# A change to a kernel

A Trainium2 kernel in raw Bass. Each change is traced through the code before it is run; then its result is given, and at the end why.

## The inputs

From the reference program:

~~~python
kernel_name = 'mk_cond_resid_d2_seqx_r2_7f5997'
_drawn_inputs = setup_inputs
def setup_inputs(seed: int=0):
    np.random.seed(seed)
    _w = jnp.asarray
    def _rec_inputs():
        import jax
        import jax.numpy as jnp
        _rk = jax.random.key(seed)
        x = -0.000125 + 0.9999 * jax.random.normal(jax.random.fold_in(_rk, 1), (8, 512, 512), jnp.float32)
        _lenS = 512 - jax.random.randint(jax.random.fold_in(_rk, 7), (8,), 0, max(1, 512 // 4) + 1, jnp.int32)
        _lenS2 = 512 - jax.random.randint(jax.random.fold_in(_rk, 8), (8,), 0, max(1, 512 // 4) + 1, jnp.int32)
        cond_1024 = 0.00513981 + 1.0024 * jax.random.normal(jax.random.fold_in(_rk, 11), (8, 512), jnp.float32)
        return (x, cond_1024)
    x, cond_1024 = _rec_inputs()
    def _L0_cond_setup():
        import jax, jax.numpy as jnp
        import numpy as np
        IN_FEATURES = 512
        OUT_FEATURES = 512
        BATCH = 32
        SEQ = 512
        EPS = 1e-08
        key = jax.random.key(seed)
        k1, k2, k3 = jax.random.split(key, 3)
        Efou = jax.random.normal(k1, (BATCH, SEQ, IN_FEATURES), dtype=jnp.float32)
        y = jax.random.normal(k2, (BATCH, IN_FEATURES), dtype=jnp.float32)
        weight = jax.random.normal(k3, (IN_FEATURES, OUT_FEATURES), dtype=jnp.float32)
        return {'Efou': Efou, 'y': y, 'weight': weight}
    _L0_cond_all = _L0_cond_setup()
    _L0_cond_in = {k: v for k, v in _L0_cond_all.items() if k in ('weight',)}
    del _L0_cond_all
    def _L1_cond_setup():
        import jax, jax.numpy as jnp
        import numpy as np
        EPS = 1e-08
        key = jax.random.key(seed)
        ks = jax.random.split(key, 8)
        B, S, D, H = (8, 1024, 512, 512)
        scale = 1.0 / np.sqrt(D)
        return {'input_seq': jax.random.normal(ks[0], (B, S, D), dtype=jnp.float32), 'initial_hidden': jax.random.normal(ks[1], (B, H), dtype=jnp.float32), 'W_f': jax.random.normal(ks[2], (H, D), dtype=jnp.float32) * scale, 'b_f': jnp.zeros((H,), dtype=jnp.float32), 'W_i': jax.random.normal(ks[3], (H, D), dtype=jnp.float32) * scale, 'b_i': jnp.zeros((H,), dtype=jnp.float32), 'W_h': jax.random.normal(ks[4], (H, D), dtype=jnp.float32) * scale, 'b_h': jnp.zeros((H,), dtype=jnp.float32)}
    _L1_cond_all = _L1_cond_setup()
    _L1_cond_in = {k: v for k, v in _L1_cond_all.items() if k in ('W_f', 'b_f', 'W_i', 'b_i', 'W_h', 'b_h')}
    del _L1_cond_all
    return {'x': x, 'cond_1024': cond_1024, 'L0_cond_weight': _L0_cond_in['weight'], 'L1_cond_W_f': _L1_cond_in['W_f'], 'L1_cond_b_f': _L1_cond_in['b_f'], 'L1_cond_W_i': _L1_cond_in['W_i'], 'L1_cond_b_i': _L1_cond_in['b_i'], 'L1_cond_W_h': _L1_cond_in['W_h'], 'L1_cond_b_h': _L1_cond_in['b_h']}
def setup_inputs(seed=0):
    import zlib
    import numpy as np
    out = dict(_drawn_inputs(seed))
    spreads = {'L1_cond_b_f': (0.0, 0.8), 'L1_cond_b_i': (0.0, 0.8), 'L1_cond_b_h': (0.0, 0.8)}
    factors = {'L1_cond_W_f': 6.228, 'L1_cond_W_i': 7.557, 'L1_cond_W_h': 4.47}
    for name, (base, spread) in spreads.items():
        noise = np.random.default_rng([zlib.crc32(name.encode()), seed]).standard_normal(out[name].shape)
        drawn = base * np.exp(spread * noise) if base else spread * noise
        out[name] = jnp.asarray(drawn.astype(out[name].dtype))
    for name, factor in factors.items():
        out[name] = (out[name] * factor).astype(out[name].dtype)
    return out
~~~

## The kernel

This version passes the check below. Lines that stand in the diff are not repeated here, as marked.

~~~python
from contextlib import ExitStack
import numpy as np
import concourse.bass as bass
from concourse import mybir
F32 = mybir.dt.float32
F32R = mybir.dt.float32r
ALU = mybir.AluOpType
ACT = mybir.ActivationFunctionType
P = 128
B, S, D = 8, 512, 512
KT = D // P
TU = 2
UNITS = B * KT // TU
GATES = 3
LAYER_EPS = 1e-8
GATE_EPS = 1e-8
Y_SCALE = float(np.float32(1.0) / np.sqrt(np.float32(D)))
LN_EXP_SET = "natural_log_exp_and_others"
def build(nc, x_d, y_d, bias_d, w_d, out_d):
    with ExitStack() as ctx:
        def sbuf(name, shape, dt=F32):
            return ctx.enter_context(nc.sbuf_tensor(name, shape, dt))
        def bank(name):
            return ctx.enter_context(nc.psum_tensor(name, [P, S], F32))
        def sem(name):
            return ctx.enter_context(nc.semaphore(name))
        w_hi = [sbuf(f"w_hi{m}", [P, KT, D], F32R) for m in range(1 + GATES)]
        w_lo = [sbuf(f"w_lo{m}", [P, KT, D], F32R) for m in range(1 + GATES)]
        y = sbuf("y", [P, KT, B])
# ... lines 30 to 35 stand in the diff
        demod = sbuf("demod", [P, KT, B])
        x_in = [sbuf(f"x_in{p}", [P, KT, S]) for p in range(2)]
        xs_hi = [sbuf(f"xs_hi{p}", [P, KT, S], F32R) for p in range(2)]
        xs_lo = [sbuf(f"xs_lo{p}", [P, KT, S], F32R) for p in range(2)]
        x1 = [sbuf(f"x1_{p}", [P, KT, S]) for p in range(2)]
        x1_hi = [sbuf(f"x1_hi{p}", [P, KT, S], F32R) for p in range(2)]
        x1_lo = [sbuf(f"x1_lo{p}", [P, KT, S], F32R) for p in range(2)]
        work = sbuf("work", [P, 2, 5, TU, S])
        forget = [work[:, p, 0] for p in range(2)]
        value = [work[:, p, 1] for p in range(2)]
# ... lines 46 to 65 stand in the diff
        w_hi_done = sem("w_hi_done")
        w_lo_done = sem("w_lo_done")
        xs_hi_done = sem("xs_hi_done")
        xs_lo_done = sem("xs_lo_done")
        layer0_mm = sem("layer0_mm")
        x1_done = sem("x1_done")
        x1_hi_done = sem("x1_hi_done")
        x1_lo_done = sem("x1_lo_done")
        gate_mm = [sem(f"gate_mm{g}") for g in range(GATES)]
        sig_f_done = sem("sig_f_done")
        sig_i_done = sem("sig_i_done")
        gsum_done = sem("gsum_done")
        cand_done = sem("cand_done")
        ln_done = sem("ln_done")
        seed_done = sem("seed_done")
        newton_done = sem("newton_done")
        recip_done = sem("recip_done")
        fnorm_done = sem("fnorm_done")
        info_done = sem("info_done")
        ret_done = sem("ret_done")
        suffix_done = sem("suffix_done")
# ... lines 87 to 186 stand in the diff
            def split_w(m):
                act.wait_ge(w_loaded[m], 16)
                act.activation(w_hi[m][:], stage[m], ACT.Copy).then_inc(w_hi_done, 1)
            def sigmoids(b, ht, v):
                n = KT * b + ht
                for g, (dst, done) in enumerate(((forget[v], sig_f_done), (value[v], sig_i_done))):
                    act.wait_ge(gate_mm[g], n + 1)
                    act.activation(dst[:, ht % TU, :], gate_ps[g][ht % 2][:], ACT.Sigmoid,
                                   bias=bias[:, g, ht:ht + 1]).then_inc(done, 1)
            def recip_seed(u, v):
                act.preload_act_table_set(LN_EXP_SET)
                act.wait_ge(gsum_done, TU * u + TU)
                act.activation(seed[v], gsum[v], ACT.Ln).then_inc(ln_done, 1)
                act.wait_ge(ln_done, u + 1)
# ... lines 201 to 276 stand in the diff
                dve.wait_ge(x1_hi_done, KT * b + ht + 1)
                dve.tensor_tensor(x1_lo[q][:, ht, :], x1[q][:, ht, :], x1_hi[q][:, ht, :].bitcast(F32),
                                  ALU.subtract).then_inc(x1_lo_done, 1)
            def gate_sum(b, ht, v):
                t = ht % TU
# ... lines 282 to 302 stand in the diff
                dve.wait_ge(ret_done, u + 1)
                for t in range(TU):
                    dve.tensor_tensor_scan(forget[v][:, t, ::-1], ret[v][:, t, ::-1],
                                           ret[v][:, t, ::-1], 1.0, ALU.mult, ALU.bypass)\
                        .then_inc(suffix_done, 1)
            def scaled_info(u, v):
# ... lines 309 to 430 stand in the diff
    from concourse.bass_utils import run_bass_kernel_spmd
    def tiled(a):
        return np.asarray(a).reshape(KT, P, -1).transpose(1, 0, 2)
    arrays = {
        "x": np.ascontiguousarray(np.asarray(x).reshape(B, S, KT, P).transpose(0, 3, 2, 1)),
        "y": np.ascontiguousarray(tiled(np.asarray(cond_1024).T)),
        "bias": np.ascontiguousarray(np.stack(
            [np.asarray(v).reshape(KT, P).T for v in (L1_cond_b_f, L1_cond_b_i, L1_cond_b_h)], axis=1)),
        "w": np.ascontiguousarray(np.stack(
            [tiled(L0_cond_weight)] + [tiled(np.asarray(w).T) for w in (L1_cond_W_f, L1_cond_W_i, L1_cond_W_h)])),
    }
    nc = bacc.Bacc("TRN2", target_bir_lowering=False, num_devices=1)
    aps = {n: nc.dram_tensor("in_" + n, a.shape, F32, kind="ExternalInput").ap() for n, a in arrays.items()}
    out = nc.dram_tensor("out", (B, P, KT, S), F32, kind="ExternalOutput").ap()
    build(nc, aps["x"], aps["y"], aps["bias"], aps["w"], out)
    r = run_bass_kernel_spmd(nc, [{"in_" + n: a for n, a in arrays.items()}], core_ids=[0])
    return np.ascontiguousarray(r.results[0]["out"].transpose(0, 3, 2, 1)).reshape(B, S, D)
~~~

## The check

Each version is built for the chip and then run in the instruction-level simulator with its race detector on. The run must end, and the outputs must be finite and agree with the reference within bounds. A version can fail by a data race, a semaphore race, a deadlock, NaN or inf, wrong values, a read of memory that it has not written, or a refusal by the build. The simulator fills memory that was never written with NaN and refuses most reads of bytes that still belong to an earlier tile.

## Change 1, to the kernel above

~~~diff
--- before.py
+++ after.py
@@ -30,6 +30,7 @@
         bias = sbuf("bias", [P, GATES, KT])
         ys = sbuf("ys", [P, KT, B])
         ys_sq = sbuf("ys_sq", [P, KT, B])
+        ys_sq_parts = sbuf("ys_sq_parts", [P, KT, 2, B], F32R)
         demod_sum = sbuf("demod_sum", [P, KT, B])
         demod_root = sbuf("demod_root", [P, KT, B])
         demod_seed = sbuf("demod_seed", [P, KT, B])
@@ -46,20 +47,28 @@
         gsum = [work[:, p, 2] for p in range(2)]
         seed = [work[:, p, 3] for p in range(2)]
         ret = [work[:, p, 4] for p in range(2)]
-        stage = [x1[0][:], work[:, 0, 0:4].rearrange("p a t s -> p (a t) s")[:, 0:4],
-                 work[:, 0, 0:4].rearrange("p a t s -> p (a t) s")[:, 4:8],
-                 work[:, 1, 0:4].rearrange("p a t s -> p (a t) s")[:, 0:4]]
-        w0_sq = x1[1]
+        even, odd = (work[:, p, 0:4].rearrange("p a t s -> p (a t) s") for p in range(2))
+        stage = [x1[0][:], even[:, 0:KT], even[:, KT:2 * KT], odd[:, 0:KT]]
+        w0_sq, w0_sq_hi, w0_sq_lo = x1[1], x1_hi[1], x1_lo[1]
         layer0_ps = [bank(f"layer0_ps{i}") for i in range(2)]
         gate_ps = [[bank(f"gate_ps{g}_{i}") for i in range(2)] for g in range(GATES)]
-        demod_ps = layer0_ps[1]
+        demod_ps = gate_ps[2][0]
+        early_ps = {(0, 0): layer0_ps[0], (0, 1): layer0_ps[1], (0, 2): gate_ps[0][0],
+                    (0, 3): gate_ps[1][0], (1, 0): gate_ps[0][1], (1, 1): gate_ps[1][1]}
+        late_cand_ps = [gate_ps[2][0], gate_ps[2][1], layer0_ps[0], layer0_ps[1]]
         y_loaded = sem("y_loaded")
         bias_loaded = sem("bias_loaded")
+        w0_loaded = [sem(f"w0_loaded{kt}") for kt in range(KT)]
         w_loaded = [sem(f"w_loaded{m}") for m in range(1 + GATES)]
+        x0_loaded = [sem(f"x0_loaded{kt}") for kt in range(KT)]
         x_loaded = [sem(f"x_loaded{p}") for p in range(2)]
         out_stored = [sem(f"out_stored{p}") for p in range(2)]
+        tail_stored = sem("tail_stored")
         ys_done = sem("ys_done")
+        w0_hi_done = sem("w0_hi_done")
+        w0_lo_done = sem("w0_lo_done")
         w0_sq_done = sem("w0_sq_done")
+        w0_sq_lo_done = sem("w0_sq_lo_done")
         demod_mm = sem("demod_mm")
         demod_step = sem("demod_step")
         root_done = sem("root_done")
@@ -87,100 +96,148 @@
         scaled_done = sem("scaled_done")
         prefix_done = sem("prefix_done")
         cumsum_done = sem("cumsum_done")
-        hidden_done = sem("hidden_done")
-        out_done = sem("out_done")
+        prefix_added = sem("prefix_added")
+        cumsum_added = sem("cumsum_added")
+        tail_scale_done = sem("tail_scale_done")
+        tail_scaled_done = sem("tail_scaled_done")
+        tail_cumsum_done = sem("tail_cumsum_done")
+        tail_out_done = sem("tail_out_done")
         UNIT_ORDER = [[("gates", 0), ("layer0", 0), ("gates", 1), ("layer0", 1)],
                       [("gates", 2), ("layer0", 2), ("layer0", 3), ("gates", 3)]]
+        FIRST_ORDER = [[("gates", 0), ("gates", 1)], UNIT_ORDER[1]]
+        TAIL_ORDER = [[("gates", 0), ("gates", 1)], [("gates", 2), ("gates", 3)]]
+        LAST = B - 1
         block = ctx.enter_context(nc.Block())
         @block.sync
         def _(sp):
-            def load_x(b, q):
-                sp.dma_start(x_in[q][:], x_d[b]).then_inc(x_loaded[q], 16)
             def reload_x(b, q):
                 sp.wait_ge(x1_done, KT * (b - 2) + KT)
-                load_x(b, q)
+                sp.dma_start(x_in[q][:], x_d[b]).then_inc(x_loaded[q], 16)
             def store(u, b, q, h):
-                sp.wait_ge(out_done, u + 1)
+                sp.wait_ge(cumsum_added, 16 * (u + 1))
                 sp.dma_start(out_d[b, :, TU * h:TU * h + TU, :],
                              x1[q][:, TU * h:TU * h + TU, :]).then_inc(out_stored[h], 16)
-            sp.dma_start(y[:], y_d).then_inc(y_loaded, 16)
-            sp.dma_start(stage[0], w_d[0]).then_inc(w_loaded[0], 16)
-            load_x(0, 0)
+            for kt in range(KT):
+                sp.dma_start(stage[0][:, kt, :], w_d[0, :, kt, :]).then_inc(w0_loaded[kt], 16)
+            sp.dma_start(x_in[1][:], x_d[1]).then_inc(x_loaded[1], 16)
             for m in (1, 2, 3):
                 sp.dma_start(stage[m], w_d[m]).then_inc(w_loaded[m], 16)
             sp.dma_start(bias[:], bias_d).then_inc(bias_loaded, 16)
-            load_x(1, 1)
             reload_x(2, 0)
             with sp.Fori(0, 2) as j:
                 for q in range(2):
                     for h in range(2):
                         store(4 * j + 2 * q + h, 2 * j + q, q, h)
                     reload_x(2 * j + 3 + q, 1 - q)
-            for b in range(4, B):
+            for b in range(4, LAST):
                 for h in range(2):
                     store(2 * b + h, b, b % 2, h)
                 if b == 4:
                     reload_x(7, 1)
+            for ht in range(KT):
+                sp.wait_ge(tail_out_done, ht + 1)
+                sp.dma_start(out_d[LAST, :, ht, :], x1[LAST % 2][:, ht, :]).then_inc(tail_stored, 16)
             for h in range(2):
-                sp.wait_ge(out_stored[h], 16 * B)
+                sp.wait_ge(out_stored[h], 16 * LAST)
+            sp.wait_ge(tail_stored, 16 * KT)
+        @block.gpsimd
+        def _(pool):
+            def add(addend, done, u, q, h):
+                pool.dma_start(x1[q][:, TU * h:TU * h + TU, :], addend, accum_op=ALU.add)\
+                    .then_inc(done, 16)
+            def hidden(u, q, h):
+                pool.wait_ge(prefix_done, TU * u + TU)
+                add(ret[h], prefix_added, u, q, h)
+                pool.wait_ge(cumsum_done, TU * u + TU)
+                pool.wait_ge(prefix_added, 16 * (u + 1))
+                add(value[h], cumsum_added, u, q, h)
+            with pool.Fori(0, 3) as j:
+                for k in range(4):
+                    hidden(4 * j + k, k // 2, k % 2)
+            for k in range(2):
+                hidden(12 + k, 0, k)
+            for k in range(2):
+                pool.wait_ge(prefix_done, TU * (14 + k) + TU)
+                add(ret[k], prefix_added, 14 + k, 1, k)
         @block.tensor
         def _(pe):
-            def split_product(ps, m, ht, x_hi, x_lo, ready, base):
+            def product(ps, m, ht, kt, x_hi, x_lo):
                 cols = slice(ht * P, ht * P + P)
+                pe.matmul(ps[:], w_hi[m][:, kt, cols], x_hi[:, kt, :], start=kt == 0, stop=False)
+                pe.matmul(ps[:], w_lo[m][:, kt, cols], x_hi[:, kt, :], start=False, stop=False)
+                return pe.matmul(ps[:], w_hi[m][:, kt, cols], x_lo[:, kt, :], start=False,
+                                 stop=kt == KT - 1)
+            def layer0(b, q, ht, ps=None):
+                n = KT * b + ht
+                if ps is None:
+                    ps = layer0_ps[ht % 2]
+                    pe.wait_ge(x1_done, n - 1)
                 for kt in range(KT):
-                    if ready is not None:
-                        pe.wait_ge(ready, base + kt + 1)
-                    pe.matmul(ps[:], w_hi[m][:, kt, cols], x_hi[:, kt, :], start=kt == 0, stop=False)
-                    pe.matmul(ps[:], w_lo[m][:, kt, cols], x_hi[:, kt, :], start=False, stop=False)
-                    last = pe.matmul(ps[:], w_hi[m][:, kt, cols], x_lo[:, kt, :], start=False,
-                                     stop=kt == KT - 1)
-                return last
-            def layer0(b, q, ht, first):
-                n = KT * b + ht
-                if not first or ht >= 2:
-                    pe.wait_ge(x1_done, n - 1)
-                split_product(layer0_ps[ht % 2], 0, ht, xs_hi[q], xs_lo[q],
-                              xs_lo_done if ht == 0 else None, KT * b).then_inc(layer0_mm, 1)
+                    if ht == 0:
+                        pe.wait_ge(xs_lo_done, KT * b + kt + 1)
+                    last = product(ps, 0, ht, kt, xs_hi[q], xs_lo[q])
+                last.then_inc(layer0_mm, 1)
+            def gate(g, b, q, ht, ps):
+                for kt in range(KT):
+                    if ht == 0 and g == 0:
+                        pe.wait_ge(x1_lo_done, KT * b + kt + 1)
+                    last = product(ps, 1 + g, ht, kt, x1_hi[q], x1_lo[q])
+                last.then_inc(gate_mm[g], 1)
+            def bank_read(g, n):
+                pe.wait_ge((sig_f_done, sig_i_done, cand_done)[g], n - 1)
             def gates(b, q, ht, first):
-                n = KT * b + ht
                 for g in range(GATES):
                     if first and ht == 0:
-                        pe.wait_ge(w_lo_done, 2 + g)
-                    if not first or ht >= 2:
-                        pe.wait_ge((sig_f_done, sig_i_done, cand_done)[g], n - 1)
-                    split_product(gate_ps[g][ht % 2], 1 + g, ht, x1_hi[q], x1_lo[q],
-                                  x1_lo_done if ht == 0 and g == 0 else None, KT * b)\
-                        .then_inc(gate_mm[g], 1)
-            def phase(b, q, first=False, last=False):
+                        pe.wait_ge(w_lo_done, 1 + g)
+                    if first and ht < 2:
+                        pe.wait_ge(x1_done, KT + 2 * ht)
+                    else:
+                        bank_read(g, KT * b + ht)
+                    gate(g, b, q, ht, gate_ps[g][ht % 2])
+            def phase(b, q, order=UNIT_ORDER, first=False):
                 for h in range(2):
-                    for what, ht in UNIT_ORDER[h]:
+                    for what, ht in order[h]:
                         if what == "gates":
                             gates(b, q, ht, first)
-                        elif not last:
-                            layer0(b + 1, 1 - q, ht, False)
-            pe.wait_ge(ys_done, 2)
-            pe.wait_ge(w0_sq_done, 1)
-            for ht in range(KT):
+                        else:
+                            layer0(b + 1, 1 - q, ht)
+            for kt in range(KT):
+                pe.wait_ge(w0_lo_done, kt + 1)
+                pe.wait_ge(xs_lo_done, kt + 1)
+                for ht in range(KT):
+                    last = product(early_ps[0, ht], 0, ht, kt, xs_hi[0], xs_lo[0])
+                    if kt == KT - 1:
+                        last.then_inc(layer0_mm, 1)
+            pe.wait_ge(ys_done, 4)
+            pe.wait_ge(w0_sq_lo_done, 1)
+            for ht in range(KT):
+                cols = slice(ht * P, ht * P + P)
+                c = 2 * B * ht
                 for kt in range(KT):
-                    last = pe.matmul(demod_ps[:, ht * B:ht * B + B], w0_sq[:, kt, ht * P:ht * P + P],
-                                     ys_sq[:, kt, :], start=kt == 0, stop=kt == KT - 1)
+                    pe.matmul(demod_ps[:, c:c + 2 * B], w0_sq_hi[:, kt, cols],
+                              ys_sq_parts[:, kt].rearrange("p a b -> p (a b)"), start=kt == 0, stop=False)
+                    last = pe.matmul(demod_ps[:, c:c + B], w0_sq_lo[:, kt, cols],
+                                     ys_sq_parts[:, kt, 0, :], start=False, stop=kt == KT - 1)
             last.then_inc(demod_mm, 1)
-            pe.wait_ge(w_lo_done, 1)
-            for ht in range(KT):
-                if ht == 1:
-                    pe.wait_ge(demod_step, 1)
-                layer0(0, 0, ht, True)
-            phase(0, 0, first=True)
+            for ht in range(2):
+                layer0(1, 1, ht, early_ps[1, ht])
+            phase(0, 0, FIRST_ORDER, first=True)
             with pe.Fori(0, 3) as j:
                 phase(2 * j + 1, 1)
                 phase(2 * j + 2, 0)
-            phase(B - 1, 1, last=True)
+            for ht in range(KT):
+                for g in range(2):
+                    bank_read(g, KT * LAST + ht)
+                    gate(g, LAST, LAST % 2, ht, gate_ps[g][ht % 2])
+            for ht in range(KT):
+                if ht < 2:
+                    bank_read(2, KT * LAST + ht)
+                gate(2, LAST, LAST % 2, ht, late_cand_ps[ht])
         @block.scalar
         def _(act):
-            def split_x(b, q):
-                for kt in range(KT):
-                    act.activation(xs_hi[q][:, kt, :], x_in[q][:, kt, :], ACT.Copy,
-                                   scale=ys[:, kt, bass.ds(b, 1)]).then_inc(xs_hi_done, 1)
+            def split_x_tile(b, q, kt):
+                act.activation(xs_hi[q][:, kt, :], x_in[q][:, kt, :], ACT.Copy,
+                               scale=ys[:, kt, bass.ds(b, 1)]).then_inc(xs_hi_done, 1)
             def split_x1(b, q, ht):
                 act.wait_ge(x1_done, KT * b + ht + 1)
                 act.activation(x1_hi[q][:, ht, :], x1[q][:, ht, :], ACT.Copy).then_inc(x1_hi_done, 1)
@@ -201,76 +258,79 @@
                 act.activation(seed[v], seed[v], ACT.Exp, scale=-1.0).then_inc(seed_done, 1)
             def retention(u, v):
                 act.wait_ge(fnorm_done, u + 1)
-                act.activation(ret[v], forget[v], ACT.Copy, bias=GATE_EPS, scale=-1.0)\
-                    .then_inc(ret_done, 1)
-            def step(u, b, q, h, load_next, split=None, has_front=True, has_layer0=True, free=True):
-                v = (2 * q + h + 1) % 2
+                act.activation(ret[v], forget[v], ACT.Copy, bias=GATE_EPS).then_inc(ret_done, 1)
+            def step(u, b, q, h, split=None, order=UNIT_ORDER, has_layer0=True, free=True):
+                v = 1 - h
                 if split is not None:
-                    sb, sq, index = split
-                    act.wait_ge(x_loaded[sq], 16 * (index + 1))
+                    sb, sq, loads = split
+                    act.wait_ge(x_loaded[sq], 16 * loads)
                     act.wait_ge(layer0_mm, KT * (sb - 2) + KT)
-                    split_x(sb, sq)
+                    for kt in range(KT):
+                        split_x_tile(sb, sq, kt)
                 recip_seed(u, v)
-                if not has_front:
-                    retention(u, v)
-                    return
                 if free:
-                    act.wait_ge(out_done, u)
-                for k, (what, ht) in enumerate(UNIT_ORDER[h]):
+                    act.wait_ge(cumsum_added, 16 * u)
+                for k, (what, ht) in enumerate(order[h]):
                     if what == "gates":
-                        sigmoids(b, ht, 1 - v)
+                        sigmoids(b, ht, h)
                     elif has_layer0:
                         split_x1(b + 1, 1 - q, ht)
                     if k == 0:
                         retention(u, v)
-            act.wait_ge(w_loaded[0], 16)
+            act.dma_start(y[:], y_d).then_inc(y_loaded, 16)
+            for kt in range(KT):
+                act.dma_start(x_in[0][:, kt, :], x_d[0, :, kt, :]).then_inc(x0_loaded[kt], 16)
+            act.preload_act_table_set("sqrt_and_others")
+            for kt in range(KT):
+                act.wait_ge(w0_loaded[kt], 16)
+                act.activation(w_hi[0][:, kt, :], stage[0][:, kt, :], ACT.Copy).then_inc(w0_hi_done, 1)
+                if kt == 0:
+                    act.wait_ge(ys_done, 1)
+                act.wait_ge(x0_loaded[kt], 16)
+                split_x_tile(0, 0, kt)
             act.activation(w0_sq[:], stage[0], ACT.Square).then_inc(w0_sq_done, 1)
-            split_w(0)
-            act.wait_ge(ys_done, 1)
-            act.wait_ge(x_loaded[0], 16)
-            split_x(0, 0)
-            act.wait_ge(demod_step, 1)
+            act.wait_ge(w0_sq_done, 1)
+            act.activation(w0_sq_hi[:], w0_sq[:], ACT.Copy).then_inc(w0_sq_done, 1)
+            act.wait_ge(x_loaded[1], 16)
+            for kt in range(KT):
+                split_x_tile(1, 1, kt)
+            split_w(1)
+            act.wait_ge(demod_step, 2)
             act.activation(demod_root[:], demod_sum[:], ACT.Sqrt).then_inc(root_done, 1)
-            split_w(1)
-            split_x1(0, 0, 0)
-            split_x1(0, 0, 1)
             split_w(2)
-            split_x1(0, 0, 2)
-            split_x1(0, 0, 3)
+            for ht in range(KT):
+                split_x1(0, 0, ht)
             split_w(3)
-            act.wait_ge(x_loaded[1], 16)
-            split_x(1, 1)
+            for ht in range(2):
+                split_x1(1, 1, ht)
             act.wait_ge(bias_loaded, 16)
-            for what, ht in UNIT_ORDER[0]:
-                if what == "gates":
-                    sigmoids(0, ht, 0)
-                else:
-                    split_x1(1, 1, ht)
-            step(0, 0, 0, 1, False, free=False)
+            for ht in range(2):
+                sigmoids(0, ht, 0)
+            step(0, 0, 0, 1, free=False)
             with act.Fori(0, 3) as j:
                 for k in range(1, 5):
-                    u = 4 * j + k
                     front = k + 1
-                    split = (2 * j + (k - 1) // 2 + 2, (k - 1) // 2 % 2, j + 1) if k % 2 else None
-                    step(u, 2 * j + front // 2, front // 2 % 2, front % 2, False, split)
-            step(13, 7, 1, 0, False, has_layer0=False)
-            step(14, 7, 1, 1, False, has_layer0=False)
-            step(15, None, 1, 0, False, has_front=False)
+                    q = (k - 1) // 2
+                    split = (2 * j + q + 2, q, j + 1 + q) if k % 2 else None
+                    step(4 * j + k, 2 * j + front // 2, front // 2 % 2, front % 2, split)
+            for u in (13, 14):
+                step(u, LAST, 1, u - 13, order=TAIL_ORDER, has_layer0=False)
+            recip_seed(15, 1)
+            retention(15, 1)
         @block.vector
         def _(dve):
-            def split_x(b, q):
-                for kt in range(KT):
-                    dve.wait_ge(xs_hi_done, KT * b + kt + 1)
-                    dve.scalar_tensor_tensor(xs_lo[q][:, kt, :], x_in[q][:, kt, :],
-                                             ys[:, kt, bass.ds(b, 1)], xs_hi[q][:, kt, :].bitcast(F32),
-                                             ALU.mult, ALU.subtract).then_inc(xs_lo_done, 1)
+            def split_x_tile(b, q, kt):
+                dve.wait_ge(xs_hi_done, KT * b + kt + 1)
+                dve.scalar_tensor_tensor(xs_lo[q][:, kt, :], x_in[q][:, kt, :],
+                                         ys[:, kt, bass.ds(b, 1)], xs_hi[q][:, kt, :].bitcast(F32),
+                                         ALU.mult, ALU.subtract).then_inc(xs_lo_done, 1)
             def split_w(m):
-                dve.wait_ge(w_hi_done, m + 1)
+                dve.wait_ge(w_hi_done, m)
                 dve.tensor_tensor(w_lo[m][:], stage[m], w_hi[m][:].bitcast(F32), ALU.subtract)\
                     .then_inc(w_lo_done, 1)
-            def residual0(b, q, ht):
+            def residual0(b, q, ht, ps=None):
                 dve.wait_ge(layer0_mm, KT * b + ht + 1)
-                dve.scalar_tensor_tensor(x1[q][:, ht, :], layer0_ps[ht % 2][:],
+                dve.scalar_tensor_tensor(x1[q][:, ht, :], (ps or layer0_ps[ht % 2])[:],
                                          demod[:, ht, bass.ds(b, 1)], x_in[q][:, ht, :],
                                          ALU.mult, ALU.add).then_inc(x1_done, 1)
             def split_x1(b, q, ht):
@@ -282,21 +342,22 @@
                 dve.wait_ge(sig_i_done, KT * b + ht + 1)
                 dve.scalar_tensor_tensor(gsum[v][:, t, :], forget[v][:, t, :], GATE_EPS,
                                          value[v][:, t, :], ALU.add, ALU.add).then_inc(gsum_done, 1)
-            def candidate(b, ht, v):
+            def candidate(b, ht, v, ps):
                 t = ht % TU
                 dve.wait_ge(gate_mm[2], KT * b + ht + 1)
                 dve.wait_ge(gsum_done, KT * b + ht + 1)
-                dve.scalar_tensor_tensor(value[v][:, t, :], gate_ps[2][ht % 2][:],
-                                         bias[:, 2, ht:ht + 1], value[v][:, t, :],
-                                         ALU.add, ALU.mult).then_inc(cand_done, 1)
+                dve.scalar_tensor_tensor(value[v][:, t, :], ps[:], bias[:, 2, ht:ht + 1],
+                                         value[v][:, t, :], ALU.add, ALU.mult).then_inc(cand_done, 1)
             def norms(u, v):
                 dve.wait_ge(seed_done, u + 1)
-                dve.tensor_tensor(gsum[v], gsum[v], seed[v], ALU.mult).then_inc(newton_done, 1)
+                dve.scalar_tensor_tensor(gsum[v], gsum[v], -1.0, seed[v], ALU.mult, ALU.mult)\
+                    .then_inc(newton_done, 1)
                 dve.wait_ge(newton_done, u + 1)
-                dve.scalar_tensor_tensor(gsum[v], gsum[v], 2.0, seed[v], ALU.subtract, ALU.mult)\
+                dve.scalar_tensor_tensor(gsum[v], gsum[v], 2.0, seed[v], ALU.add, ALU.mult)\
                     .then_inc(recip_done, 1)
                 dve.wait_ge(recip_done, u + 1)
                 dve.tensor_tensor(forget[v], forget[v], gsum[v], ALU.mult).then_inc(fnorm_done, 1)
+            def new_info(u, v):
                 dve.wait_ge(cand_done, TU * u + TU)
                 dve.tensor_tensor(value[v], value[v], gsum[v], ALU.mult).then_inc(info_done, 1)
             def suffix_products(u, v):
@@ -309,122 +370,131 @@
                 dve.wait_ge(info_done, u + 1)
                 dve.wait_ge(suffix_done, TU * u + TU)
                 dve.tensor_tensor(value[v], value[v], forget[v], ALU.mult).then_inc(scaled_done, 1)
-            def prefix_products(u, v, b, h):
+            def prefix_products(u, v, b):
+                dve.wait_ge(suffix_done, TU * u + TU)
                 for t in range(TU):
                     dve.tensor_tensor_scan(ret[v][:, t, :], ret[v][:, t, :], ret[v][:, t, :],
-                                           y[:, TU * h + t, bass.ds(b, 1)], ALU.mult, ALU.bypass)\
+                                           y[:, TU * v + t, bass.ds(b, 1)], ALU.mult, ALU.bypass)\
                         .then_inc(prefix_done, 1)
-            def cumsums(u, v):
+            def cumsum(v, t, done):
+                dve.tensor_tensor_scan(value[v][:, t, :], value[v][:, t, :], value[v][:, t, :], 0.0,
+                                       ALU.add, ALU.bypass).then_inc(done, 1)
+            def step(u, b, q, h, bu, split=None, stored=None, order=UNIT_ORDER):
+                v = 1 - h
+                if split is not None:
+                    for kt in range(KT):
+                        split_x_tile(*split, kt)
+                norms(u, v)
+                new_info(u, v)
+                def gate_tile(ht):
+                    gate_sum(b, ht, h)
+                    if b is not LAST:
+                        candidate(b, ht, h, gate_ps[2][ht % 2])
+                front = order[h]
+                gate_tile(front[0][1])
+                suffix_products(u, v)
+                if b is not LAST:
+                    if stored is not None:
+                        dve.wait_ge(out_stored[h], 16 * stored)
+                    residual0(b + 1, 1 - q, front[1][1])
+                scaled_info(u, v)
+                if b is not LAST:
+                    split_x1(b + 1, 1 - q, front[1][1])
+                prefix_products(u, v, bu)
+                if front[2:3] == [("layer0", 3)]:
+                    residual0(b + 1, 1 - q, 3)
                 dve.wait_ge(scaled_done, u + 1)
                 for t in range(TU):
-                    dve.tensor_tensor_scan(value[v][:, t, :], value[v][:, t, :], value[v][:, t, :], 0.0,
-                                           ALU.add, ALU.bypass).then_inc(cumsum_done, 1)
-            def hidden(u, v):
-                dve.wait_ge(prefix_done, TU * u + TU)
-                dve.wait_ge(cumsum_done, TU * u + TU)
-                dve.tensor_tensor(ret[v], ret[v], value[v], ALU.subtract).then_inc(hidden_done, 1)
-            def output(u, v, q, h):
-                dve.wait_ge(hidden_done, u + 1)
-                part = x1[q][:, TU * h:TU * h + TU, :]
-                dve.tensor_tensor(part, part, ret[v], ALU.add).then_inc(out_done, 1)
-            def step(u, b, q, h, bu, split=None, stored=None, has_layer0=True):
-                v = (h + 1) % 2
-                w = 1 - v
-                hu = v
-                qu = q if h else 1 - q
-                if split is not None:
-                    split_x(*split)
-                norms(u, v)
-                front = UNIT_ORDER[h]
-                def take(k):
-                    what, ht = front[k]
+                    cumsum(v, t, cumsum_done)
+                for what, ht in front[2:]:
                     if what == "gates":
-                        gate_sum(b, ht, w)
-                        candidate(b, ht, w)
-                    elif has_layer0:
-                        if k == 1 and stored is not None:
-                            dve.wait_ge(out_stored[v ^ 1], 16 * stored)
-                        residual0(b + 1, 1 - q, ht)
-                        if k == 1:
-                            return ht
+                        gate_tile(ht)
+                    else:
+                        if ht != 3:
+                            residual0(b + 1, 1 - q, ht)
                         split_x1(b + 1, 1 - q, ht)
-                    return None
-                take(0)
-                suffix_products(u, v)
-                take(1)
-                scaled_info(u, v)
-                if has_layer0:
-                    split_x1(b + 1, 1 - q, front[1][1])
-                prefix_products(u, v, bu, hu)
-                cumsums(u, v)
-                if front[2][0] == "layer0":
-                    take(2)
-                    hidden(u, v)
-                    output(u, v, qu, hu)
-                else:
-                    hidden(u, v)
-                    output(u, v, qu, hu)
-                    take(2)
-                take(3)
             dve.wait_ge(y_loaded, 16)
             dve.tensor_scalar(ys[:], y[:], Y_SCALE, None, ALU.mult).then_inc(ys_done, 1)
             dve.wait_ge(ys_done, 1)
             dve.tensor_tensor(ys_sq[:], ys[:], ys[:], ALU.mult).then_inc(ys_done, 1)
-            split_w(0)
-            split_x(0, 0)
-            flat = [t[:].rearrange("p k b -> p (k b)")
-                    for t in (demod_sum, demod_root, demod_seed, demod)]
-            total, root, first, d = flat
+            dve.wait_ge(ys_done, 2)
+            dve.tensor_copy(ys_sq_parts[:, :, 0, :], ys_sq[:]).then_inc(ys_done, 1)
+            dve.wait_ge(ys_done, 3)
+            dve.tensor_tensor(ys_sq_parts[:, :, 1, :], ys_sq[:], ys_sq_parts[:, :, 0, :].bitcast(F32),
+                              ALU.subtract).then_inc(ys_done, 1)
+            for kt in range(KT):
+                dve.wait_ge(w0_hi_done, kt + 1)
+                dve.tensor_tensor(w_lo[0][:, kt, :], stage[0][:, kt, :], w_hi[0][:, kt, :].bitcast(F32),
+                                  ALU.subtract).then_inc(w0_lo_done, 1)
+                split_x_tile(0, 0, kt)
+            dve.wait_ge(w0_sq_done, 2)
+            dve.tensor_tensor(w0_sq_lo[:], w0_sq[:], w0_sq_hi[:].bitcast(F32), ALU.subtract)\
+                .then_inc(w0_sq_lo_done, 1)
+            for kt in range(KT):
+                split_x_tile(1, 1, kt)
+            sums = demod_ps[:, 0:2 * B * KT].rearrange("p (k a b) -> p k a b", a=2, b=B)
+            total, root, inverse, d = demod_sum[:], demod_root[:], demod_seed[:], demod[:]
             dve.wait_ge(demod_mm, 1)
-            dve.tensor_scalar(total, demod_ps[:, 0:KT * B], LAYER_EPS, None, ALU.add)\
-                .then_inc(demod_step, 1)
+            dve.tensor_scalar(total, sums[:, :, 0, :], LAYER_EPS, None, ALU.add).then_inc(demod_step, 1)
+            dve.wait_ge(demod_step, 1)
+            dve.tensor_tensor(total, sums[:, :, 1, :], total, ALU.add).then_inc(demod_step, 1)
             dve.wait_ge(root_done, 1)
-            dve.reciprocal(first, root).then_inc(demod_step, 1)
-            dve.wait_ge(demod_step, 2)
-            dve.tensor_tensor(d, total, first, ALU.mult).then_inc(demod_step, 1)
+            dve.reciprocal(inverse, root).then_inc(demod_step, 1)
             dve.wait_ge(demod_step, 3)
-            dve.tensor_tensor(d, d, first, ALU.mult).then_inc(demod_step, 1)
+            dve.tensor_tensor(d, total, inverse, ALU.mult).then_inc(demod_step, 1)
             dve.wait_ge(demod_step, 4)
+            dve.tensor_tensor(d, d, inverse, ALU.mult).then_inc(demod_step, 1)
+            dve.wait_ge(demod_step, 5)
             dve.tensor_scalar(d, d, -0.5, 1.5, ALU.mult, ALU.add).then_inc(demod_step, 1)
-            dve.wait_ge(demod_step, 5)
-            dve.tensor_tensor(d, d, first, ALU.mult).then_inc(demod_step, 1)
             dve.wait_ge(demod_step, 6)
-            residual0(0, 0, 0)
-            residual0(0, 0, 1)
+            dve.tensor_tensor(d, d, inverse, ALU.mult).then_inc(demod_step, 1)
+            dve.wait_ge(demod_step, 7)
+            for ht in range(KT):
+                residual0(0, 0, ht, early_ps[0, ht])
+                if ht:
+                    split_x1(0, 0, ht - 1)
+            split_x1(0, 0, KT - 1)
             split_w(1)
-            split_x1(0, 0, 0)
-            residual0(0, 0, 2)
-            split_x1(0, 0, 1)
-            residual0(0, 0, 3)
             split_w(2)
-            split_x1(0, 0, 2)
-            split_x1(0, 0, 3)
+            for ht in range(2):
+                residual0(1, 1, ht, early_ps[1, ht])
             split_w(3)
-            split_x(1, 1)
+            for ht in range(2):
+                split_x1(1, 1, ht)
             dve.wait_ge(bias_loaded, 16)
-            for what, ht in UNIT_ORDER[0]:
-                if what == "gates":
-                    gate_sum(0, ht, 0)
-                    candidate(0, ht, 0)
-                else:
-                    residual0(1, 1, ht)
-                    split_x1(1, 1, ht)
-            step(0, 0, 0, 1, 0)
+            for ht in range(2):
+                gate_sum(0, ht, 0)
+                candidate(0, ht, 0, gate_ps[2][ht % 2])
+            step(0, 0, 0, 1, 0, order=FIRST_ORDER)
             with dve.Fori(0, 3) as j:
                 for k in range(1, 5):
                     front = k + 1
-                    split = (2 * j + (k - 1) // 2 + 2, (k - 1) // 2 % 2) if k % 2 else None
+                    split = (2 * j + (k - 1) // 2 + 2, (k - 1) // 2) if k % 2 else None
                     step(4 * j + k, 2 * j + front // 2, front // 2 % 2, front % 2, 2 * j + k // 2,
                          split, 2 * j + (k - 1) // 2 + 1)
-            step(13, 7, 1, 0, 6, has_layer0=False)
-            step(14, 7, 1, 1, 7, has_layer0=False)
-            norms(15, 1)
-            suffix_products(15, 1)
-            scaled_info(15, 1)
-            prefix_products(15, 1, 7, 1)
-            cumsums(15, 1)
-            hidden(15, 1)
-            output(15, 1, 1, 1)
+            step(13, LAST, 1, 0, LAST - 1, order=TAIL_ORDER)
+            for u, v in ((14, 0), (15, 1)):
+                norms(u, v)
+                if u == 14:
+                    for ht in (2, 3):
+                        gate_sum(LAST, ht, 1)
+                suffix_products(u, v)
+                prefix_products(u, v, LAST)
+                dve.wait_ge(suffix_done, TU * u + TU)
+                dve.tensor_tensor(gsum[v], gsum[v], forget[v], ALU.mult).then_inc(tail_scale_done, 1)
+            for ht in range(KT):
+                v, t = divmod(ht, TU)
+                part = value[v][:, t, :]
+                candidate(LAST, ht, v, late_cand_ps[ht])
+                dve.wait_ge(tail_scale_done, v + 1)
+                dve.wait_ge(cand_done, KT * LAST + ht + 1)
+                dve.tensor_tensor(part, part, gsum[v][:, t, :], ALU.mult).then_inc(tail_scaled_done, 1)
+                dve.wait_ge(tail_scaled_done, ht + 1)
+                cumsum(v, t, tail_cumsum_done)
+                dve.wait_ge(tail_cumsum_done, ht + 1)
+                dve.wait_ge(prefix_added, 16 * (2 * LAST + v + 1))
+                dve.tensor_tensor(x1[1][:, ht, :], x1[1][:, ht, :], part, ALU.add)\
+                    .then_inc(tail_out_done, 1)
 def kernel(x, cond_1024, L0_cond_weight, L1_cond_W_f, L1_cond_b_f, L1_cond_W_i, L1_cond_b_i,
            L1_cond_W_h, L1_cond_b_h):
     import concourse.bacc as bacc
~~~

### Trace

1. The diff, in order.
- Buffers: adds `ys_sq_parts`. The names `w0_sq_hi` and `w0_sq_lo` alias `x1_hi[1]` and `x1_lo[1]`. `demod_ps` moves to `gate_ps[2][0]`, and `early_ps` and `late_cand_ps` reuse existing banks.
- Semaphores: per-tile load semaphores, `prefix_added`, `cumsum_added` and tail semaphores; `hidden_done` and `out_done` go.
- SP: w0 is loaded in four pieces, stores wait on `cumsum_added`, and batch 7 is stored per tile.
- Pool: new accumulate DMAs of `ret` and `value` into `x1`.
- PE: early layer 0 kt-outer, split demodulation, `FIRST_ORDER`, and a tail with late candidates.
- ACT: loads y and x0, new prologue, `ret` scale sign, `TAIL_ORDER` steps.
- DVE: sign change in `norms`, `new_info` split off, `step` rewritten, new tail.

2. Signs. Before, `(g*s - 2)*s` gave minus the reciprocal and `ret = eps - forget`. Now `(-g*s + 2)*s` is the positive reciprocal and `ret = forget + eps`. The cumulative sum is now positive and is added rather than subtracted. The algebra agrees.

3. Are the aliases written before their reads and not overwritten too soon? `w0_sq` (`x1[1]`) is squared by ACT, `w0_sq_hi` follows under `w0_sq_done` 1, and DVE writes `w0_sq_lo` after `w0_sq_done` 2. PE waits `w0_sq_lo_done` 1 and `ys_done` 4. The first `residual0(1, 1, ...)` comes after `demod_mm`. `stage[0]` is `x1[0]`, overwritten only after `demod_mm`, so after Square and the w_lo reads. Closed.

4. PSUM. Each demodulation group starts with `start=kt == 0` over 16 columns, and groups run one after another, so a later start only clears the bits of finished groups; the Trainium skill's PSUM page says bits clear, not data. `gates(0, .., 0)` waits `x1_done` 4, after DVE read `demod_ps` and the (0,2), (0,3) banks. ht=1 waits 6, after the (1,0), (1,1) banks were read. The two DVE reads of `sums` each take one PSUM input. Closed.

5. Weight counts. `split_w(1)` on DVE waits `w_hi_done` 1, and PE waits `w_lo_done` 1+g, matching that w0 no longer counts. Sigmoid writes into `forget[0]` and `value[0]` overlay stage 1 and follow `w_lo_done` 1 through `gate_mm`. `forget[1]` overlays stage 3 and follows gate 2 of ht 0, which needs `w_lo_done` 3. Closed.

6. x loads. `x_loaded[0]` first counts b=2, so the wait is 16 at j=0, q=0. `x_loaded[1]` counts b=1 then b=3, so the wait is 32 at j=0, q=1. `j + 1 + q` gives both, and at j=2 it gives 48 for b=6 and 64 for b=7. Reloads of b=6 and b=7 wait on `x1_done` 20 and 24 and stores of units up to 9, before the splits at u=9 and u=11 need them: b=6 needs only stores up to unit 7. Closed.

7. Pool accumulates. For unit u, `hidden` waits `prefix_done` 2u+2, adds `ret`, waits `prefix_added` 16(u+1), then adds `value`. That wait separates the two read-modify-writes of the same `x1` bytes. ACT step u waits `cumsum_added` 16u before sigmoids overwrite buffer h, the one of unit u-1. Can `cumsum_added` of u+1 fill in for u? DVE's cumsum of u+1 follows its first `gate_tile`, whose sigmoid follows ACT's wait for 16(u+1). It cannot.

8. Are the `x1` reads finished before the accumulate? DVE's `split_x1` of the same batch precedes `prefix_products` of its unit and waits `x1_hi_done`, so ACT's read is over as well. Overwriting by batch b+2 waits `out_stored[h]`. Closed.

9. The last two Pool adds: `add(ret[0], prefix_added, 14, ...)` and the one for 15 have no `prefix_added` wait between them, while DVE waits 240 for v=0. The DMA page warns that two in-flight DMAs on one semaphore can satisfy the lower wait together. This is a possible semaphore race, if that point is reached.

10. Does DVE reach it? Count `gsum_done`, raised once per `gate_sum`. The prologue gives 2 (ht 0, 1). Step 0 has h=1, and `FIRST_ORDER[1]` is gates 2, layer0 2, layer0 3, gates 3: `gate_tile(front[0][1])` takes 2 and `front[2:]` takes 3, total 4. Loop step u=1 has h=0: `gate_tile(0)`, then `front[2:]` holds gates 1 and layer0 1, total 6. A middle step u=6 ends at 16. The last loop step u=12 ends at 28.

11. Step 13 is `step(13, LAST, 1, 0, LAST - 1, order=TAIL_ORDER)`. With h=0, `front` is `[("gates", 0), ("gates", 1)]`. `gate_tile(front[0][1])` performs `gate_sum(7, 0, 0)`, giving 29. `front[1]` is touched only under `if b is not LAST`, as a layer-0 index. `front[2:3]` is empty, and `for what, ht in front[2:]` has no trips. Is `gate_sum(LAST, 1, 0)` anywhere else? The tail loop runs only `for ht in (2, 3): gate_sum(LAST, ht, 1)`. So ht=1 is never summed.

12. Consequence: ACT's `step(14, ...)` calls `recip_seed(14, 0)`, which does `act.wait_ge(gsum_done, TU * u + TU)`, that is 30. The count is 29. DVE, after step 13, enters `norms(14, 0)` and waits `seed_done` 15, which only ACT's `recip_seed(14)` would raise. The further sums for ht 2 and 3 stand after `norms(14)` on DVE, so they cannot raise the count. ACT waits for DVE and DVE waits for ACT.

13. Does ACT get that far? ACT step 13 iterates over both TAIL entries, so sigmoids for ht 0 and 1 are done, and PE supplies the gates in ht order. `new_info(13)` needs `cand_done` 28, all from batches up to 6. Nothing earlier blocks, and the point is reached.

14. Weighing. The missing `gate_sum(LAST, 1, 0)` leaves `gsum_done` at 29 against a wait for 30 on every schedule. The shared `prefix_added` of step 9 lies behind that point and is never reached. Earlier hazards closed. The forecast is a hang at ACT's `recip_seed(14)` with DVE stuck in `norms(14)`.

Verdict before the run: it deadlocks (chance of passing: 3 in 100).

### Result

The version deadlocked.

~~~text
DeadlockException: Deadlock detected!
simulate(): machine quiescent with 19 timeline(s) still parked — deadlock:
  core 0 I-1518: parked on SemWait { wait: SyncWait { sync_type: semaphore, id: 140, ant_name: Some("gsum_done"), wait_mode: sem_ge_imm, wait_value: Some(30), wait_reg: None }, receive_overhead_ns: 8 }
  core 0 I-157: parked on SemWait { wait: SyncWait { sync_type: semaphore, id: 158, ant_name: Some("tail_out_done"), wait_mode: sem_ge_imm, wait_value: Some(1), wait_reg: None }, receive_overhead_ns: 0 }
  core 0 I-2033: parked on SemWait { wait: SyncWait { sync_type: semaphore, id: 143, ant_name: Some("seed_done"), wait_mode: sem_ge_imm, wait_value: Some(15), wait_reg: None }, receive_overhead_ns: 7 }
[cut]
~~~

## Trying a fix

Steps 11 and 12: I-1518 is `recip_seed(14, 0)` at `gsum_done` 30, short of `gate_sum(LAST, 1, 0)`; I-2033 is `norms(14, 0)` at `seed_done` 15; I-157 is the first tail store. The message is cut. Step 9's shared `prefix_added` gets an ordering wait too.

~~~diff
--- before.py
+++ after.py
@@ -159,4 +159,5 @@
             for k in range(2):
                 pool.wait_ge(prefix_done, TU * (14 + k) + TU)
+                pool.wait_ge(prefix_added, 16 * (14 + k))
                 add(ret[k], prefix_added, 14 + k, 1, k)
         @block.tensor
@@ -474,4 +475,5 @@
                          split, 2 * j + (k - 1) // 2 + 1)
             step(13, LAST, 1, 0, LAST - 1, order=TAIL_ORDER)
+            gate_sum(LAST, 1, 0)
             for u, v in ((14, 0), (15, 1)):
                 norms(u, v)
~~~

The sum needs only sigmoids that ACT step 13 issues before `recip_seed(14, 0)`, so `gsum_done` reaches 30, and 32 after ht 2 and 3. Pool's wait for 240 puts unit 15's increments after unit 14's, closing the early pass of DVE's wait, and adds no cycle. The remaining risk is a fault in the tail that the hang hid, such as its late candidate banks or numerical bounds. Chance of passing: 87 in 100.

The patched version passed the check.

The run confirms that DVE and ACT pass unit 14 and that the outputs agree with the reference; the patched version was not run on a chip. The missing `gate_sum` is supplied, which is a cure. No run tested either hunk alone, so no run shows whether the check asks for the Pool hunk. At k=0 its wait for 224 repeats `hidden(13)`; at k=1 it gives up the overlap of the last two adds. The `front[2:]` loop was another place to mend.

## Why change 1 failed

A wait whose increment is never issued cannot be met; here that follows from the code's own count. A chip would hang as well (not run); the Trainium skill's hang page names unsatisfiable semaphore waits as a cause. Before the change every order had four entries, and `take(2)` in step 13 summed ht 1.

For `prefix_added` the rule is about order: an increment that a wait did not count is safe if it comes after the wait or after the counted increments. The add of unit 15 had neither. Before the change DVE made these additions itself.

The trace in hindsight. The forecast of the trace was right. Steps 10 to 12 decided it, and the result bears out step 13, that the point is reached. The first run does not settle step 9, since it stopped before Pool issued the two adds. By the code, the increments of unit 15 could help fill DVE's wait for 240. In the patched version Pool waits for 240 before it issues that add, so they come after the counted ones.

To carry over. When a schedule list is shortened for a tail, walk every consumer that indexes or slices it by fixed position, and count the semaphore each entry should raise against the next wait on another engine.
